# Matmul moved to a split-precision float32r scheme, with a flat input layout, piecewise loads and new cross-engine ordering

A Trainium2 kernel in raw Bass, reviewed for correctness before it was run.

## The reference

~~~python
import numpy as np
import jax
import jax.numpy as jnp
def _softmax(x, axis=-1):
    return jax.nn.softmax(x, axis=axis)
def _gelu(x):
    return jax.nn.gelu(x, approximate=True)
def _silu(x):
    return jax.nn.silu(x)
def _sigmoid(x):
    return jax.nn.sigmoid(x)
def _layernorm(x, axis=-1, eps=1e-05):
    m = jnp.mean(x, axis=axis, keepdims=True)
    v = jnp.var(x, axis=axis, keepdims=True)
    return (x - m) / jnp.sqrt(v + eps)
def _scatter_add(tgt, idx, src, axis=0):
    return tgt.at[idx].add(src)
def _segment_sum(src, seg, n):
    return jax.ops.segment_sum(src, seg, n)
kernel_name = 'mk_rec_standalone_d1_rec_r8_5ec8dd'
def setup_inputs(seed: int=0):
    np.random.seed(seed)
    _w = jnp.asarray
    def _rec_inputs():
        import jax
        import jax.numpy as jnp
        _rk = jax.random.key(seed)
        r_x = -0.000125008 + 0.999885 * jax.random.normal(jax.random.fold_in(_rk, 1), (512, 512), jnp.float32)
        return r_x
    r_x = _rec_inputs()
    def _L0_rec_setup():
        import jax, jax.numpy as jnp
        import numpy as np
        N_DIM = 512
        K_DIM = 256
        BATCH = 1024
        key = jax.random.key(seed)
        k_x, k_v, k_w, k_b = jax.random.split(key, 4)
        x = jax.random.normal(k_x, (BATCH, N_DIM), dtype=jnp.float32)
        V = 0.001 * jax.random.normal(k_v, (N_DIM, K_DIM), dtype=jnp.float32)
        bound = 1.0 / np.sqrt(N_DIM)
        w = jax.random.uniform(k_w, (N_DIM,), dtype=jnp.float32, minval=-bound, maxval=bound)
        b = jax.random.uniform(k_b, (1,), dtype=jnp.float32, minval=-bound, maxval=bound)
        return {'x': x, 'V': V, 'w': w, 'b': b}
    _L0_rec_all = _L0_rec_setup()
    _L0_rec_in = {k: v for k, v in _L0_rec_all.items() if k in ('V', 'w', 'b')}
    del _L0_rec_all
    return {'r_x': r_x, 'L0_rec_V': _L0_rec_in['V'], 'L0_rec_w': _L0_rec_in['w'], 'L0_rec_b': _L0_rec_in['b']}
def reference(r_x, L0_rec_V, L0_rec_w, L0_rec_b):
    import jax
    import jax.numpy as jnp
    def _L0_rec_ref(x, V, w, b):
        import jax, jax.numpy as jnp
        import numpy as np
        N_DIM = 512
        K_DIM = 256
        BATCH = 1024
        linear_outs = x @ w[:, None] + b
        v_v = V @ V.T
        xm = x @ v_v
        interaction = jnp.sum(xm * x, axis=1, keepdims=True)
        return linear_outs + interaction
    y = _L0_rec_ref(r_x, L0_rec_V, L0_rec_w, L0_rec_b)
    return y
_drawn_inputs = setup_inputs
def setup_inputs(seed=0):
    import zlib
    import numpy as np
    out = dict(_drawn_inputs(seed))
    spreads = {}
    factors = {'L0_rec_V': 2.972}
    for name, (base, spread) in spreads.items():
        noise = np.random.default_rng([zlib.crc32(name.encode()), seed]).standard_normal(out[name].shape)
        drawn = base * np.exp(spread * noise) if base else spread * noise
        out[name] = jnp.asarray(drawn.astype(out[name].dtype))
    for name, factor in factors.items():
        out[name] = (out[name] * factor).astype(out[name].dtype)
    return out
~~~

## The kernel before

This version passed the check below.

~~~python
from contextlib import ExitStack
import concourse.bass as bass
from concourse import mybir
P = 128
F32 = mybir.dt.float32
BF16 = mybir.dt.bfloat16
ALU = mybir.AluOpType
ACT = mybir.ActivationFunctionType
WARM_STEPS = 6
WARM_WIDE = 512
def kernel_body(nc: bass.Bass, packed: bass.AP, out: bass.AP, wide: int):
    _, CHUNKS, LINE = packed.shape
    LINEAR = wide - 2
    BIAS = wide - 1
    TILES = (LINE - wide) // P
    HEAD = wide + P
    with ExitStack() as ctx:
        def sb(name, shape, dt=F32):
            return ctx.enter_context(nc.sbuf_tensor(name, shape, dt))
        def sem(name):
            return ctx.enter_context(nc.semaphore(name))
        lines = sb("lines", [P, CHUNKS, LINE])
        squares = sb("squares", [P, TILES, LINEAR])
        sums = sb("sums", [P, TILES])
        result = sb("result", [P, TILES])
        warm_act = sb("warm_act", [P, 1])
        proj = [ctx.enter_context(nc.psum_tensor(f"proj{t}", [P, 512], F32)) for t in range(TILES)]
        ones = nc.const_aps.tensor(1.0, (P, WARM_WIDE), BF16)
        warm_out = ctx.enter_context(nc.psum_tensor("warm_out", [P, 512], F32))
        head_in = sem("head_in")
        rest_in = sem("rest_in")
        chunk_in = [None] + [sem(f"chunk_in{c}") for c in range(1, CHUNKS)]
        warm_set = sem("warm_set")
        tile_projected = sem("tile_projected")
        tile_squared = sem("tile_squared")
        tile_added = sem("tile_added")
        stored = sem("stored")
        block = ctx.enter_context(nc.Block())
        @block.sync
        def _(sp):
            sp.dma_start(lines[:, 0, 0:HEAD], packed[:, 0, 0:HEAD]).then_inc(head_in, 16)
            for c in range(1, CHUNKS, 2):
                sp.dma_start(lines[:, c, :], packed[:, c, :]).then_inc(chunk_in[c], 16)
            sp.wait_ge(tile_added, TILES)
            sp.dma_start(out, result[:, :]).then_inc(stored, 16)
            sp.wait_ge(stored, 16)
        @block.scalar
        def _(act):
            act.dma_start(lines[:, 0, HEAD:LINE], packed[:, 0, HEAD:LINE]).then_inc(rest_in, 16)
            for c in range(2, CHUNKS, 2):
                act.dma_start(lines[:, c, :], packed[:, c, :]).then_inc(chunk_in[c], 16)
            act.wait_ge(warm_set, 1)
            nc.scalar.activation(warm_act[:, :], warm_act[:, :], ACT.Square)
            for t in range(TILES):
                act.wait_ge(tile_projected, t + 1)
                nc.scalar.activation(squares[:, t, :], proj[t][:, 0:LINEAR], ACT.Square,
                                     accum_out=sums[:, t:t + 1]).then_inc(tile_squared, 1)
        @block.tensor
        def _(pe):
            for _ in range(WARM_STEPS):
                nc.tensor.matmul(warm_out[:, 0:WARM_WIDE], ones[:, 0:P], ones, start=True, stop=True)
            for c in range(CHUNKS):
                if c > 0:
                    pe.wait_ge(chunk_in[c], 16)
                for t in range(TILES):
                    if c == 0 and t == 0:
                        pe.wait_ge(head_in, 16)
                    if c == 0 and t == 1:
                        pe.wait_ge(rest_in, 16)
                    mm = nc.tensor.matmul(proj[t][:, 0:wide - 1],
                                          lines[:, c, wide + t * P:wide + (t + 1) * P],
                                          lines[:, c, 0:wide - 1], start=(c == 0), stop=(c == CHUNKS - 1))
                    if c == CHUNKS - 1:
                        mm.then_inc(tile_projected, 1)
        @block.vector
        def _(dve):
            nc.vector.memset(warm_act[:, :], 1.0).then_inc(warm_set, 1)
            dve.wait_ge(head_in, 16)
            for t in range(TILES):
                dve.wait_ge(tile_squared, t + 1)
                nc.vector.scalar_tensor_tensor(out=result[:, t:t + 1], in0=proj[t][:, LINEAR:LINEAR + 1],
                                               scalar=lines[:, 0, BIAS:BIAS + 1], in1=sums[:, t:t + 1],
                                               op0=ALU.add, op1=ALU.add).then_inc(tile_added, 1)
def kernel(r_x, L0_rec_V, L0_rec_w, L0_rec_b):
    import numpy as np
    import concourse.bacc as bacc
    from concourse.bass_utils import run_bass_kernel_spmd
    x, V, w, b = (np.ascontiguousarray(a) for a in (r_x, L0_rec_V, L0_rec_w, L0_rec_b))
    rows, n = x.shape
    tiles, chunks = rows // P, n // P
    xt = x.reshape(P, tiles, n).transpose(2, 1, 0).reshape(n, rows)
    packed = np.concatenate([V, w[:, None], np.broadcast_to(b[None, :], (n, 1)), xt], axis=1)
    packed = np.ascontiguousarray(packed.reshape(chunks, P, -1).transpose(1, 0, 2))
    nc = bacc.Bacc("TRN2", target_bir_lowering=False, num_devices=1)
    packed_in = nc.dram_tensor("packed", packed.shape, F32, kind="ExternalInput").ap()
    out = nc.dram_tensor("out", (P, tiles), F32, kind="ExternalOutput").ap()
    kernel_body(nc, packed_in, out, V.shape[1] + 2)
    r = run_bass_kernel_spmd(nc, [{"packed": packed}], core_ids=[0])
    return r.results[0]["out"].reshape(rows, 1)
~~~

## The change

The kernel computes x@w + b + sum((x@V)^2) with faster matmuls. Each fp32 operand is split into a float32r high part, made by ScalarE, and a float32r remainder, made by VectorE. TensorE accumulates hi·hi, hi·lo and lo·hi in one fp32 PSUM group per row tile. The input is packed into one flat line per partition, so six loads arrive in the order of use. The first block runs as a plain fp32 matmul while the first splits are being made. The late chunks are ordered by tile, so squaring and adding overlap the remaining matmuls.

~~~diff
--- before.py
+++ after.py
@@ -2,98 +2,150 @@
 import concourse.bass as bass
 from concourse import mybir
 P = 128
 F32 = mybir.dt.float32
+F32R = mybir.dt.float32r
 BF16 = mybir.dt.bfloat16
 ALU = mybir.AluOpType
 ACT = mybir.ActivationFunctionType
+EARLY = 2
 WARM_STEPS = 6
 WARM_WIDE = 512
-def kernel_body(nc: bass.Bass, packed: bass.AP, out: bass.AP, wide: int):
-    _, CHUNKS, LINE = packed.shape
+def layout(chunks, tiles, wide):
+    v_at, x_at, at = {}, {}, 0
+    for c in range(EARLY):
+        v_at[c] = at
+        for t in range(tiles):
+            x_at[c, t] = at + wide + t * P
+        at += wide + tiles * P
+    for c in range(EARLY, chunks):
+        v_at[c] = at
+        at += wide
+    for t in range(tiles):
+        for c in range(EARLY, chunks):
+            x_at[c, t] = at
+            at += P
+    return v_at, x_at, at
+def kernel_body(nc: bass.Bass, packed: bass.AP, out: bass.AP, chunks: int, wide: int):
     LINEAR = wide - 2
     BIAS = wide - 1
-    TILES = (LINE - wide) // P
-    HEAD = wide + P
+    TILES = out.shape[1]
+    LATE = chunks - EARLY
+    v_at, x_at, LINE = layout(chunks, TILES, wide)
+    loads = [(v_at[0], x_at[0, 1]), (x_at[0, 1], v_at[1])]
+    loads += [(v_at[c], v_at[c + 1]) for c in range(1, EARLY)]
+    loads += [(v_at[EARLY], x_at[EARLY, TILES // 2])]
+    loads += [(x_at[EARLY, t], x_at[EARLY, t] + LATE * P) for t in range(TILES // 2, TILES)]
+    pieces = [(v_at[0], v_at[0] + wide), (x_at[0, 1], v_at[1])]
+    for c in range(1, EARLY):
+        pieces += [(v_at[c], v_at[c] + wide), (v_at[c] + wide, v_at[c + 1])]
+    pieces += [(v_at[EARLY], x_at[EARLY, 0]), (x_at[EARLY, 0], x_at[EARLY, TILES // 2])]
+    pieces += [(x_at[EARLY, t], x_at[EARLY, t] + LATE * P) for t in range(TILES // 2, TILES)]
+    def piece_of(at):
+        return next(i for i, (a, b) in enumerate(pieces) if a <= at < b)
+    def load_of(at):
+        return next(i for i, (a, b) in enumerate(loads) if a <= at < b)
     with ExitStack() as ctx:
         def sb(name, shape, dt=F32):
             return ctx.enter_context(nc.sbuf_tensor(name, shape, dt))
         def sem(name):
             return ctx.enter_context(nc.semaphore(name))
-        lines = sb("lines", [P, CHUNKS, LINE])
+        line = sb("line", [P, LINE])
+        hi = sb("hi", [P, LINE], F32R)
+        lo = sb("lo", [P, LINE], F32R)
         squares = sb("squares", [P, TILES, LINEAR])
         sums = sb("sums", [P, TILES])
         result = sb("result", [P, TILES])
         warm_act = sb("warm_act", [P, 1])
         proj = [ctx.enter_context(nc.psum_tensor(f"proj{t}", [P, 512], F32)) for t in range(TILES)]
         ones = nc.const_aps.tensor(1.0, (P, WARM_WIDE), BF16)
         warm_out = ctx.enter_context(nc.psum_tensor("warm_out", [P, 512], F32))
-        head_in = sem("head_in")
-        rest_in = sem("rest_in")
-        chunk_in = [None] + [sem(f"chunk_in{c}") for c in range(1, CHUNKS)]
+        loaded = [sem(f"loaded{i}") for i in range(len(loads))]
         warm_set = sem("warm_set")
+        hi_ready = sem("hi_ready")
+        lo_ready = sem("lo_ready")
         tile_projected = sem("tile_projected")
         tile_squared = sem("tile_squared")
         tile_added = sem("tile_added")
         stored = sem("stored")
         block = ctx.enter_context(nc.Block())
         @block.sync
         def _(sp):
-            sp.dma_start(lines[:, 0, 0:HEAD], packed[:, 0, 0:HEAD]).then_inc(head_in, 16)
-            for c in range(1, CHUNKS, 2):
-                sp.dma_start(lines[:, c, :], packed[:, c, :]).then_inc(chunk_in[c], 16)
+            for i, (a, b) in enumerate(loads):
+                sp.dma_start(line[:, a:b], packed[:, a:b]).then_inc(loaded[i], 16)
             sp.wait_ge(tile_added, TILES)
             sp.dma_start(out, result[:, :]).then_inc(stored, 16)
             sp.wait_ge(stored, 16)
         @block.scalar
         def _(act):
-            act.dma_start(lines[:, 0, HEAD:LINE], packed[:, 0, HEAD:LINE]).then_inc(rest_in, 16)
-            for c in range(2, CHUNKS, 2):
-                act.dma_start(lines[:, c, :], packed[:, c, :]).then_inc(chunk_in[c], 16)
             act.wait_ge(warm_set, 1)
             nc.scalar.activation(warm_act[:, :], warm_act[:, :], ACT.Square)
+            for a, b in pieces:
+                act.wait_ge(loaded[load_of(a)], 16)
+                nc.scalar.copy(hi[:, a:b], line[:, a:b]).then_inc(hi_ready, 1)
             for t in range(TILES):
                 act.wait_ge(tile_projected, t + 1)
                 nc.scalar.activation(squares[:, t, :], proj[t][:, 0:LINEAR], ACT.Square,
                                      accum_out=sums[:, t:t + 1]).then_inc(tile_squared, 1)
-        @block.tensor
-        def _(pe):
-            for _ in range(WARM_STEPS):
-                nc.tensor.matmul(warm_out[:, 0:WARM_WIDE], ones[:, 0:P], ones, start=True, stop=True)
-            for c in range(CHUNKS):
-                if c > 0:
-                    pe.wait_ge(chunk_in[c], 16)
-                for t in range(TILES):
-                    if c == 0 and t == 0:
-                        pe.wait_ge(head_in, 16)
-                    if c == 0 and t == 1:
-                        pe.wait_ge(rest_in, 16)
-                    mm = nc.tensor.matmul(proj[t][:, 0:wide - 1],
-                                          lines[:, c, wide + t * P:wide + (t + 1) * P],
-                                          lines[:, c, 0:wide - 1], start=(c == 0), stop=(c == CHUNKS - 1))
-                    if c == CHUNKS - 1:
-                        mm.then_inc(tile_projected, 1)
         @block.vector
         def _(dve):
             nc.vector.memset(warm_act[:, :], 1.0).then_inc(warm_set, 1)
-            dve.wait_ge(head_in, 16)
+            for i, (a, b) in enumerate(pieces):
+                dve.wait_ge(loaded[load_of(a)], 16)
+                dve.wait_ge(hi_ready, i + 1)
+                nc.vector.tensor_tensor(lo[:, a:b], line[:, a:b], hi[:, a:b].bitcast(F32),
+                                        ALU.subtract).then_inc(lo_ready, 1)
             for t in range(TILES):
                 dve.wait_ge(tile_squared, t + 1)
                 nc.vector.scalar_tensor_tensor(out=result[:, t:t + 1], in0=proj[t][:, LINEAR:LINEAR + 1],
-                                               scalar=lines[:, 0, BIAS:BIAS + 1], in1=sums[:, t:t + 1],
+                                               scalar=line[:, BIAS:BIAS + 1], in1=sums[:, t:t + 1],
                                                op0=ALU.add, op1=ALU.add).then_inc(tile_added, 1)
+        @block.tensor
+        def _(pe):
+            def project(c, t, x_part, v_part, first=False, last=False):
+                x, v = x_at[c, t], v_at[c]
+                return nc.tensor.matmul(proj[t][:, 0:wide], x_part[:, x:x + P], v_part[:, v:v + wide],
+                                        start=first, stop=last)
+            def times_hi_x(c, t, first=False):
+                pe.wait_ge(hi_ready, piece_of(x_at[c, t]) + 1)
+                project(c, t, hi, hi, first=first)
+                pe.wait_ge(lo_ready, piece_of(v_at[c]) + 1)
+                project(c, t, hi, lo)
+            def times_lo_x(c, t, last=False):
+                pe.wait_ge(lo_ready, piece_of(x_at[c, t]) + 1)
+                return project(c, t, lo, hi, last=last)
+            for _ in range(WARM_STEPS):
+                nc.tensor.matmul(warm_out[:, 0:WARM_WIDE], ones[:, 0:P], ones, start=True, stop=True)
+            pe.wait_ge(loaded[0], 16)
+            project(0, 0, line, line, first=True)
+            for c in range(EARLY):
+                for t in range(1 if c == 0 else 0, TILES):
+                    times_hi_x(c, t, first=(c == 0))
+                for t in range(1 if c == 0 else 0, TILES):
+                    times_lo_x(c, t)
+            for t in range(TILES):
+                for c in range(EARLY, chunks):
+                    times_hi_x(c, t)
+                for c in range(EARLY, chunks):
+                    mm = times_lo_x(c, t, last=(c == chunks - 1))
+                mm.then_inc(tile_projected, 1)
 def kernel(r_x, L0_rec_V, L0_rec_w, L0_rec_b):
     import numpy as np
     import concourse.bacc as bacc
     from concourse.bass_utils import run_bass_kernel_spmd
     x, V, w, b = (np.ascontiguousarray(a) for a in (r_x, L0_rec_V, L0_rec_w, L0_rec_b))
     rows, n = x.shape
-    tiles, chunks = rows // P, n // P
-    xt = x.reshape(P, tiles, n).transpose(2, 1, 0).reshape(n, rows)
-    packed = np.concatenate([V, w[:, None], np.broadcast_to(b[None, :], (n, 1)), xt], axis=1)
-    packed = np.ascontiguousarray(packed.reshape(chunks, P, -1).transpose(1, 0, 2))
+    tiles, chunks, wide = rows // P, n // P, V.shape[1] + 2
+    xt = x.reshape(P, tiles, chunks, P).transpose(3, 2, 1, 0)
+    vwb = np.concatenate([V, w[:, None], np.broadcast_to(b[None, :], (n, 1))], axis=1)
+    v_at, x_at, line = layout(chunks, tiles, wide)
+    packed = np.empty((P, line), np.float32)
+    for c, at in v_at.items():
+        packed[:, at:at + wide] = vwb[c * P:(c + 1) * P]
+    for (c, t), at in x_at.items():
+        packed[:, at:at + P] = xt[:, c, t]
     nc = bacc.Bacc("TRN2", target_bir_lowering=False, num_devices=1)
     packed_in = nc.dram_tensor("packed", packed.shape, F32, kind="ExternalInput").ap()
     out = nc.dram_tensor("out", (P, tiles), F32, kind="ExternalOutput").ap()
-    kernel_body(nc, packed_in, out, V.shape[1] + 2)
+    kernel_body(nc, packed_in, out, chunks, wide)
     r = run_bass_kernel_spmd(nc, [{"packed": packed}], core_ids=[0])
     return r.results[0]["out"].reshape(rows, 1)
~~~

## The check

The check is the build for the chip, then a run in the instruction-level simulator with its race detector on. The run must end, and the outputs must be finite and agree with the reference within bounds. The ways it can end:

A. it passes
B. a data race: two accesses to the same memory (SBUF, PSUM or DRAM) that nothing orders, a PSUM bank conflict among them
C. a semaphore race: a wait that different increments can meet, or an increment or clear that is not ordered with a wait and can change what the wait sees
D. deadlock or hang: instructions wait on each other for ever, whether the build finds the cycle, the simulator stops, or the run times out
E. NaN or inf turns up in an output or on the way
F. wrong values: finite, but they differ from the reference by more than the check allows
G. a read of memory that was never written or still holds another tile's data, or an access out of bounds
H. the build refuses the kernel: no space, an operand or instruction that the hardware rules do not allow, or a check of the builder such as low-precision accumulation
I. the chip stops the program with an error

## The review, before the run

Sizes: chunks = 4, tiles = 4, wide = 258, EARLY = 2.

**Layout.** `v_at` = 0, 770, 1540, 1798. The early x blocks start at 258, 386, 514, 642 and at 1028, 1156, 1284, 1412. The late x blocks run from 2056 to LINE = 3080, ordered by tile and then chunk. Host packing uses the same `layout` and fills every column. `xt[k, c, t, p]` is x[p·4+t, c·128+k], which matches the final `reshape(rows, 1)`.

**Loads and pieces.** The six loads are 0–386, 386–770, 770–1540, 1540–2568, 2568–2824 and 2824–3080. The eight pieces are 0–258, 386–770, 770–1028, 1028–1540, 1540–2056, 2056–2568, 2568–2824 and 2824–3080. Each piece lies inside one load, so `load_of(a)` on its start suffices.

**Unwritten bytes.** Columns 258–386 of `hi` and `lo` are never written. They hold only x(0,0), which `project(0, 0, line, line, first=True)` reads from `line` after `loaded[0]`. Both EARLY loops skip t = 0 when c = 0, so neither the gap nor a failing `piece_of` lookup is reached.

**hi, ScalarE to TensorE.** `times_hi_x` waits for the x piece only, yet it also reads the V part. The V piece index is always lower: 0 before 1, 2 before 3, 4 before 5, 6 and 7. ScalarE increments `hi_ready` in piece order, so the V part is covered.

**lo, VectorE to TensorE.** hi·lo waits for `piece_of(v_at[c]) + 1`, and lo·hi waits for the x piece. The hi V operand of lo·hi was already covered by the earlier `times_hi_x` on the same block. VectorE reads `hi` after `hi_ready >= i + 1` and `line` after its load.

**Counts.** `hi_ready` and `lo_ready` each reach 8, and the largest wait is 8. Each load semaphore has one DMA adding 16. `tile_projected`, `tile_squared` and `tile_added` each reach 4. No semaphore is cleared, and each has one producer engine or one DMA.

**Hang.** ScalarE finishes every copy before it waits on `tile_projected`, and VectorE finishes every subtraction before it waits on `tile_squared`. TensorE needs only loads and splits, so there is no cycle.

**PSUM.** Four `proj` banks plus `warm_out` make five. Each output is 258 fp32 columns, inside one bank. Each tile has exactly one start: the fp32 matmul for t = 0, and the first hi·hi for t = 1 to 3. Interleaved groups occupy different banks, so no start clears another group's bits under the bank rule on the Trainium skill's PSUM page. The final lo·hi at c = 3 carries both stop and the increment. ScalarE reads the bank after that, and VectorE reads it after ScalarE.

**Tail.** Column 257 of `proj` is now written with x·b and never read. Column 256 is the linear term, and `line[:, 257]` is the bias, loaded by `loaded[0]`. The output DMA waits for `tile_added >= 4`.

**Numerics.** If float32r keeps about 12 significant bits, the dropped lo·lo term is near 2^-24 relative. Outputs are around 1, so even single-pass rounding would be small. Values stay finite.

**Build rules.** `hi` and `lo` are written only as float32r, and both operands of each matmul share a dtype. The Trainium skill's DMA page treats a float32r destination as a cast from fp32, which fits rounding at the producer. The width of 258 is even, and every operand offset is even in the matmuls. SBUF use is about 40 KiB per partition.

**Least trust.** The float32r path in the builder deserves the least trust: the ScalarE copy into F32R, the subtraction with `hi[:, a:b].bitcast(F32)`, and fp32 and float32r matmuls sharing the t = 0 accumulation group. No line here contradicts a stated rule.

Chances: A 83%, B 3%, C 1%, D 1%, E 1%, F 4%, G 1%, H 5%, I 1%.

Forecast: A.

## The result

The version passed the check.

## Why

The riskiest place is TensorE reading `hi` and `lo` while ScalarE and VectorE are still producing later pieces. The eight pieces start at columns 0, 386, 770, 1028, 1540, 2056, 2568 and 2824, and each engine fills them in that order.

`times_hi_x` reads two parts of `hi` but has one wait on `hi_ready`, `pe.wait_ge(hi_ready, piece_of(x_at[c, t]) + 1)`. It covers both, because the V piece always has the lower index:
- chunk 0: V piece 0, x piece 1;
- chunk 1: V piece 2, x piece 3;
- chunks 2 and 3: V piece 4, x piece 5, 6 or 7.

A wait on the V index would have left the x part unordered. In chunk 1 it would have asked for 3 where 4 is needed. That variant is not run.

The `lo` operands have their own waits. hi·lo has `pe.wait_ge(lo_ready, piece_of(v_at[c]) + 1)`, and lo·hi has `pe.wait_ge(lo_ready, piece_of(x_at[c, t]) + 1)`. The V part of `hi` used by lo·hi was covered by the earlier `times_hi_x` for the same block. `lo` itself is written only after `dve.wait_ge(hi_ready, i + 1)`, and `line` is never rewritten.

Columns 258 to 386 of `hi` and `lo` are never written. Only block (0, 0) has its x there, and `project(0, 0, line, line, first=True)` takes it from `line`. Both loops start at `1 if c == 0 else 0`. Starting at 0 would have called `piece_of(258)`, which matches no piece, so `next` without a default would raise while the kernel is traced (not run).

Every piece lies inside one load, so the wait on `load_of(a)` covers the whole piece. The piece 2056–2568, for example, sits in the load 1540–2568. Each load has its own semaphore with one DMA, so 16 can only mean that this load is complete.

Each `proj` bank receives one start: from the fp32 product for tile 0, and from the first hi·hi of chunk 0 for tiles 1 to 3. A second start in a tile would discard what had been summed so far. Chunk 0's lo·hi products go through `times_lo_x`, which never sets start, so they add.

The increment sits on the last lo·hi of each tile. The Trainium skill's page "TensorE: Matmul & The Clock Gate" says matmuls finish in program order, so that one increment stands for the whole group. TensorE does not return to a bank after that. VectorE reads the bank only after `tile_squared`, so it never meets ScalarE there.

The waits cannot close a cycle. ScalarE finishes its eight copies before it waits on `tile_projected`, and VectorE finishes its eight subtractions before it waits on `tile_squared`.

For the numbers, `lo` is `line` minus `hi` as stored, so what the copy drops returns through hi·lo and lo·hi, up to the rounding of `lo`, which is itself stored as float32r. Of the four products of a split block, lo·lo is left out.

The evidence does not settle how many bits a float32r value keeps, or whether one hi·hi product alone would have met the bounds. No run with a term left out is shown.

## On a chip

A simulator pass leaves open how the chip rounds in the ScalarE copy to float32r and in the float32r matmuls, and whether fp32 and float32r products accumulate in one group there as they did here. It also leaves open whether the change makes the kernel faster. No chip run is shown, so this rests on nothing shown beyond the code's use of both dtypes in the bank of tile 0.

## The review in hindsight

The forecast was right. The step that decided it was working out the piece numbers and seeing that "The V piece index is always lower". That closes the one wait on `hi_ready`, which guards two operands. The check of columns 258–386 closed the only unwritten bytes of `hi` and `lo`.

Two closures were weaker than they read. "The width of 258 is even, and every operand offset is even" is offered under build rules, but no rule asking for even widths or offsets is shown. The build's pass does not prove that such a rule exists either.

"If float32r keeps about 12 significant bits" is stated as a condition, but the size of the dropped term rests on it and no run measures it. A firmer argument was in the code: VectorE subtracts the stored `hi`, so the remainder follows whatever rounding the copy applied.

Naming the float32r path as the place of least trust was reasonable, since it was the part that counting waits could not settle.

## What to carry to other kernels

When one wait guards two operands from an in-order producer, write out the piece number of each and check that the wait asks for the larger one at every call. When part of a buffer is deliberately left unfilled, check every loop that indexes the buffer for the case that would reach the gap. When an accumulation is split into more products or reordered, count the starts in each bank. Where a bank holds a single accumulation group, as each `proj` bank does here, check that there is one start, on the first product issued for that group, and that the completion increment sits on the last.
